# A change to a kernel

A Trainium2 kernel in raw Bass. Each change is traced through the code before it is run; then its result is given, and at the end why.

## The inputs

From the reference program:

~~~python
kernel_name = 'mk_vit_tower_d1_tok_img512_r4_ed41d7'
~~~

The reference program's inputs, by name, type and shape:

~~~text
x: float32 [64, 2, 104, 104]
L0_tok_gamma: float32 [10, 104, 104]
L0_tok_beta: float32 [10, 104, 104]
L0_tok_W: float32 [128, 10, 8, 8]
L0_tok_b: float32 [128]
L0_attn_Wqkv: float32 [1536, 128]
L0_attn_Wout: float32 [128, 512]
L0_attn_bout: float32 [128]
L0_attn_proj: float32 [64, 64]
L0_ffn_Wg: float32 [128, 8]
L0_ffn_W: float32 [8, 128, 512]
L0_ffn_V: float32 [8, 128, 512]
L0_ffn_W2: float32 [8, 512, 128]
~~~

## The kernel

This version passes the check below. Parts that the changes do not touch are left out, as marked.

~~~python
from contextlib import ExitStack
import numpy as np
# ... lines 3 to 8 stand in the diff
ACT = mybir.ActivationFunctionType
AX_X = mybir.AxisListType.X
B, C, S = 64, 2, 104
PATCH, HALF = 8, 4
NP1 = S // PATCH
NP2 = NP1 + 1
TOK = NP1 * NP1
D = 128
HEADS, DH, NF = 8, 64, 64
F, E = 512, 8
NTOK = B * TOK
GI = 8
NG = B // GI
R0, R1 = GI * NP1, GI * NP2
PW = S + 2 * HALF
NPAIR = B // 2
PT = 2 * TOK
CH = 85
# ... lines 27 to 29 left out
TT = 256
NT = (2 * NTOK) // TT + E
RW = D + 2
QS = DH ** -0.5
# ... lines 34 to 40 left out
def constants():
    c = np.zeros((128, NCONST), np.float32)
    def seg(k):
        return c[:, SEG[k][0]:SEG[k][1]]
# ... lines 45 to 48 left out
    seg("sel0")[:R1, :R0] = (p[:R1, None] // NP2 == np.arange(R0)[None] // NP1) / NSTAT
    edge = ((p % NP2 == 0) | (p % NP2 == NP2 - 1)).astype(np.float32)
    seg("wab")[:, 0] = 5 - 2 * edge
# ... lines 52 to 57 stand in the diff
    for ch in (0, 2):
        seg("dup")[CH - 1, 2 * ch:2 * ch + 2] = 100
    seg("tri")[:] = p[:, None] < p[None]
    seg("ones")[:] = 1
    for ch in range(4):
# ... lines 63 to 71 left out
def at_least(eng, sem, value):
    if not (isinstance(value, int) and value <= 0):
        eng.wait_ge(sem, value)
# ... lines 75 to 79 left out
def build(nc, x, gamma, beta, convw, convb, wqkv, wout, bout, proj, wg, ffw, ffv, ffw2, const, out):
    with ExitStack() as ctx:
        cst = ctx.enter_context(nc.sbuf_tensor("cst", [128, NCONST], F32))
        counts = ctx.enter_context(nc.sbuf_tensor("counts", [128, E], F32))
        sorted_rows = nc.dram_tensor("sorted_rows", [E * CAP + TT, RW], F32, kind="Internal").ap()
        bank = [ctx.enter_context(nc.psum_tensor(f"bank{i}", [128, 512], F32)) for i in range(8)]
        tokens(nc, x, gamma, beta, convw, convb, wqkv, wout, bout, proj, wg, const, out, cst, counts, sorted_rows, bank)
        experts(nc, ffw, ffv, ffw2, out, cst, counts, sorted_rows, bank)
def tokens(nc, x, gamma, beta, convw, convb, wqkv, wout, bout, proj, wg, const, out, cst, counts, sorted_rows, bank):
    with ExitStack() as ctx:
        def sb(name, shape, dt=F32):
            return ctx.enter_context(nc.sbuf_tensor(name, shape, dt))
        def sem(name):
            return ctx.enter_context(nc.semaphore(name))
# ... lines 94 to 100 stand in the diff
        nrm0 = sb("nrm0", [R0, NP1, D])
        nrm44 = sb("nrm44", [R1, NP2, D])
        colsum = sb("colsum", [R1, 4])
        part = sb("part", [R1, 4])
        imgstat = sb("imgstat", [R1, 2, 2])
        imgtmp = sb("imgtmp", [R1, 2])
        imgvar = sb("imgvar", [R1, 2])
        imgrstd = sb("imgrstd", [R1, 2])
# ... lines 109 to 130 stand in the diff
        mv = sb("mv", [CH, 2, 4, 2])
        rstd = sb("rstd", [CH, 2, 4])
        vare = sb("vare", [CH, 2, 4])
        logit = sb("logit", [CH, 4, E])
# ... lines 135 to 141 left out
        both = sb("both", [CH, 4, E])
        before = sb("before", [CH, 5, E])
        slots = sb("slots", [CH, 4, E])
        pslot = sb("pslot", [CH, 2, 4, E])
# ... lines 146 to 152 stand in the diff
        def s(name):
            if name not in S_:
                S_[name] = sem(name)
            return S_[name]
# ... lines 157 to 161 left out
        pj_raw = big[0:NF, o + 1152:o + 1280].rearrange("p (t d) -> p t d", t=2)
        pjT = big[:, o + 1280:o + 1408]
        woT = big[:, o + 1408:o + 2432].rearrange("p (j h n) -> p j h n", j=4, h=2)
# ... lines 165 to 170 stand in the diff
                for k in range(4):
                    step(4 * g + k, k, g, par, True, not (first and k < 1), not (first and k < 2),
# ... lines 173 to 177 left out
            group(NG - 1, fr=False, par=1)
            for k in range(3):
# ... lines 180 to 190 stand in the diff
        @block.sync
        def _(sp):
            sp.dma_start(cst[:], const).then_inc(s("small_in"), 16)
            sp.dma_start(wc_raw, convw.rearrange("e (g c) y x -> e g (c y x)", g=5)).then_inc(s("small_in"), 16)
            sp.dma_start(qkv_raw[:], wqkv.rearrange("(t j e) d -> e t j d", t=3, e=128)).then_inc(s("small_in"), 16)
            sp.dma_start(wo_raw, wout.rearrange("o (j e) -> o j e", j=4)).then_inc(s("small_in"), 16)
            for t in range(2):
                sp.dma_start(pj_raw[:, t], proj).then_inc(s("small_in"), 16)
            sp.dma_start(wg_sb[:], wg).then_inc(s("small_in"), 16)
            sp.dma_start(bout_sb[:], bout.rearrange("(d a) -> d a", a=1)).then_inc(s("small_in"), 16)
# ... lines 201 to 207 stand in the diff
                    img = x[bass.ds(GI * g + b, 1)].rearrange("b c y x -> (b c) y x")
                    sp.dma_start(raw0[NP1 * b:NP1 * (b + 1)], img.rearrange("c (y k) x -> y c k x", k=PATCH)
# ... lines 210 to 219 left out
            sp.wait_ge(s("pads_zero"), 1)
            load_group(0)
            sp.wait_ge(s("small_in"), 16 * NSMALL)
            pad = K("padrow").rearrange("p (a n) -> p a n", a=2)
            sp.dma_start(out[NTOK:NTOK + TT].rearrange("(a p) n -> p a n", a=2), pad[:, :, 0:D]).then_inc(s("pads_out"), 16)
            sp.dma_start(sorted_rows[E * CAP:E * CAP + TT].rearrange("(a p) n -> p a n", a=2), pad).then_inc(s("pads_out"), 16)
# ... lines 226 to 240 left out
        def _(pe):
# ... lines 242 to 246 left out
            def end(mm):
                mm.then_inc(s("setup_mm"), 1)
            pe.wait_ge(s("small_in"), 16 * NSMALL)
            o_ = begin()
# ... lines 251 to 253 left out
            o_ = begin()
            pe.transpose(o_[:, 0:128], wc_raw[:, 4], ident)
            end(pe.transpose(o_[:, 128:192], pj_raw.rearrange("p t d -> p (t d)"), ident[0:NF, 0:NF]))
            o_ = begin()
# ... lines 258 to 261 left out
            for t in range(2):
                o_ = begin()
# ... lines 264 to 268 left out
            for jj in range(2):
                o_ = begin()
# ... lines 271 to 274 left out
            for q in range(10):
                o_ = begin()
# ... lines 277 to 281 left out
            o_ = begin()
            for g in range(5):
                mm_ = pe.matmul(o_[:, 0:TOK], wct[:, g], bT[:, g].rearrange("p y x -> p (y x)"), start=(g == 0), stop=(g == 4))
            end(mm_)
# ... lines 286 to 298 stand in the diff
                    t = pe.transpose(bank[0][:, rows * i:rows * i + rows], src[:, px], ident[0:rows, 0:rows])
                t.then_inc(s("front_t"), 1)
            image_stats(0)
            for f in range(NPIECE):
                front_piece(0, f)
# ... lines 304 to 309 stand in the diff
                    for q in range(5):
                        t = pe.matmul(bank[1][:, 0:PT], wct[:, q],
# ... lines 312 to 335 stand in the diff
                    for ch in range(4):
# ... lines 337 to 390 stand in the diff
                    for i in range(2):
                        for j in range(4):
                            t = pe.matmul(bank[7][:, TOK * i:TOK * i + TOK], mm[:, pc, i, j, 0:D],
                                          qf[:, pc, j, TOK * i:TOK * i + TOK], start=(j == 0), stop=(j == 3))
                    t.then_inc(s("out_done"), 1)
                if b:
                    if a:
                        pe.wait_ge(s("h1_ready"), n + 1)
                    pe.wait_ge(s("k_exp"), 4 * mb + 4)
                    context(pb, 1, bank[1])
                    pe.wait_ge(s("g_copied"), 2 * mb + 1)
                    context_out(0, 0)
                if c:
# ... lines 404 to 409 stand in the diff
                    t.then_inc(s("h2t_done"), 1)
# ... lines 411 to 429 stand in the diff
                    t = pe.matmul(o_[:, :], xtok[0:r, p, 2 * i + h], kf[0:r, 2 * i + h], start=(h == 0), stop=(h == 1))
                t.then_inc(s("g_done"), 1)
            def context_out(i, jj):
                o_ = bank[(6, 1)[jj]]
# ... lines 434 to 437 left out
                t.then_inc(s("m_done"), 1)
            steps(pe, step)
        @block.vector
        def _(ve):
            ve.memset(raw44[:], 0.0).then_inc(s("pads_zero"), 1)
# ... lines 443 to 450 stand in the diff
            ve.tensor_copy(wvo[:, :, D:], K("e127").rearrange("p (h g) -> p h g", h=HEADS)).then_inc(s("wvo_ready"), 1)
            item = [0]
# ... lines 453 to 456 left out
            def end(t):
                t.then_inc(s("setup_copied"), 1)
            o_ = begin()
            end(ve.tensor_copy(wct[:, 0:4].rearrange("p g k -> p (g k)"), o_[:, :]))
            o_ = begin()
# ... lines 462 to 465 left out
            o_ = begin()
            for h in range(2):
# ... lines 468 to 481 stand in the diff
                               raw[:, C * g:C * g + C].rearrange("p c k (x i) -> p (c k) x i", i=PATCH)
                               ).then_inc(s("affine_patched"), 1)
            patch_affine(0)
            patch_affine(1)
            for g in range(5):
                o_ = begin()
                end(ve.tensor_copy(gam[:, g], o_[:, 0:TOK].rearrange("p (x y) -> p x y", x=NP1)))
                patch_affine(g + 2)
            for g in range(5):
                o_ = begin()
# ... lines 492 to 494 left out
            o_ = begin()
            end(ve.tensor_scalar(cbeta[:], o_[:, 0:TOK], convb_sb[:, 0:1], None, ALU.add))
            ve.wait_ge(s("setup_copied"), item[0])
            def image_parts(G):
                ve.wait_ge(s("colsum_ready"), 4 * (G + 1))
                sums = colsum[:].rearrange("p (s e) -> p e s", e=2)
                ve.tensor_scalar(part[:, 2:4], sums[:, 0], K("wab")[0:R1, 0:1], None, ALU.mult).then_inc(s("part_a"), 1)
                ve.wait_ge(s("part_a"), G + 1)
                at_least(ve, s("imgstat_done"), G)
                ve.scalar_tensor_tensor(out=part[:, 0:2], in0=sums[:, 1], scalar=K("wab")[0:R1, 1:2], in1=part[:, 2:4],
# ... lines 505 to 511 stand in the diff
                ve.tensor_tensor(imgvar[:], imgstat[:, :, 1], imgtmp[:], ALU.subtract).then_inc(s("imgvar_ready"), 1)
            def image_norm(G):
                ve.wait_ge(s("imgrstd_ready"), G + 1)
# ... lines 515 to 521 left out
            def front_piece(G, f, par):
                kind, px0, w = PIECES[f]
                ve.wait_ge(s("front_t"), NPIECE * G + f + 1)
                n_ = NP1 if kind == 0 else NP2
                src = bank[0][:, 0:GI * n_ * w].rearrange("p (x b y) -> p x b y", x=w, b=GI)
                for q, dy, dx in ([(0, 0, 0)] if kind == 0 else [(1, 1, 0), (2, 1, 1), (3, 0, 0), (4, 0, 1)]):
                    lo, hi = max(px0 - dx, 0), min(px0 + w - dx, NP1)
                    if lo >= hi:
                        continue
                    i0 = lo + dx - px0
                    dst = patches[:, par, q].rearrange("p b (y x) -> p x b y", y=NP1)
                    t = ve.tensor_tensor(dst[:, lo:hi], src[:, i0:i0 + hi - lo, :, dy:dy + NP1],
                                         gam[:, q, lo:hi].unsqueeze(2).to_broadcast([128, hi - lo, GI, NP1]), ALU.mult)
                t.then_inc(s("front_evac"), 1)
# ... lines 536 to 544 left out
            for f in range(NPIECE):
                front_piece(0, f, 0)
            def step(n, k, g, par, a, b, c, d, fr):
# ... lines 548 to 611 stand in the diff
                    for ch in range(4):
# ... lines 613 to 629 stand in the diff
                ve.wait_ge(s("topi_ready"), m + 1)
                ve.tensor_tensor(topf[:], topi[:, :, 0:2], K("dup")[0:CH].rearrange("p (c j) -> p c j", c=4), ALU.add
                                 ).then_inc(s("topf_ready"), 1)
                ve.wait_ge(s("topf_ready"), m + 1)
                for j in range(2):
                    t = ve.tensor_tensor(pick[:, j], K("iota8")[0:CH].unsqueeze(1).to_broadcast([CH, 4, E]),
                                         topf[:, :, j:j + 1].to_broadcast([CH, 4, E]), ALU.is_equal)
                t.then_inc(s("pick_ready"), 1)
                ve.wait_ge(s("pick_ready"), m + 1)
                ve.tensor_tensor(both[:], pick[:, 0], pick[:, 1], ALU.add).then_inc(s("both_ready"), 1)
                ve.wait_ge(s("both_ready"), m + 1)
                for ch in range(4):
                    ve.tensor_tensor(before[:, ch + 1], before[:, ch], both[:, ch], ALU.add).then_inc(s("before_step"), 1)
                    if ch < 3:
                        ve.wait_ge(s("before_step"), 4 * m + ch + 1)
                ve.wait_ge(s("before_step"), 4 * m + 4)
            def place(m, p, scattered):
                ve.wait_ge(s("egap_ready"), m + 1)
                ve.tensor_scalar(esum[:], egap[:], 1.0, None, ALU.add).then_inc(s("esum_ready"), 1)
                ve.wait_ge(s("esum_ready"), m + 1)
                ve.reciprocal(xrow[:, p, 0, :, D], esum[:]).then_inc(s("w0_ready"), 1)
# ... lines 651 to 661 stand in the diff
                ve.tensor_reduce(slotf[:], pslot[:], AX_X, ALU.add).then_inc(s("slotf_ready"), 1)
                ve.wait_ge(s("slotf_ready"), m + 1)
# ... lines 664 to 667 left out
        def _(ac):
            edges = sb("edges", [R1, C * PATCH, 2, HALF])
            edge_out = sb("edge_out", [R1, C * PATCH, 2, HALF])
            def image_sums(G):
                at_least(ac, s("front_t"), NPIECE * G)
                at_least(ac, s("norm_done"), 2 * G)
                at_least(ac, s("part_ready"), G)
                ac.wait_ge(s("raw_in"), 16 * NRAW * (G + 1))
# ... lines 676 to 726 stand in the diff
            def root(dst, src, tmp, eps, half, start, v_done, r_done, turn):
                po.tensor_scalar(tmp, src, eps, 1.0, ALU.add, ALU.mult).then_inc(v_done, 1)
                po.wait_ge(v_done, turn + 1)
                po.tensor_tensor(dst, tmp, half, ALU.pow).then_inc(r_done, 1)
            def image_root(G):
                wait_alone(po, setup_met, (s("imgvar_ready"), G + 1), (s("norm_done"), 2 * G))
                root(imgrstd[:], imgvar[:], imgeps[:], 1e-7, K("mhalf")[0:R1, 0:2], 0, s("imgeps_ready"), s("imgrstd_ready"), G)
# ... lines 734 to 736 left out
            def step(n, k, g, par, a, b, c, d, fr):
                mb, mc, md = n - 1, n - 2, n - 3
                pb, pc, pd = (k + 1) % 2, k % 2, (k + 1) % 2
# ... lines 740 to 747 stand in the diff
                    for ch in range(4):
# ... lines 749 to 752 left out
                if c:
                    wait_alone(po, setup_met, (s("ln2_mv"), 4 * (mc + 1)), (s("ln2_x"), mc))
                    root(rstd[:, 1], mv[:, 1, :, 1], vare[:, 1], 1e-5, K("mhalf")[0:CH], 0, s("ln2_vare"), s("ln2_rstd"), mc)
                    wait_alone(po, setup_met, (s("ln2_x"), mc + 1), (s("tok_next"), mc))
                    po.tensor_copy(xrow[:, pc, 1, :, 0:D], xrow[:, pc, 0, :, 0:D]).then_inc(s("row_ready"), 1)
                    for j in range(2):
# ... lines 759 to 764 stand in the diff
def experts(nc, ffw, ffv, ffw2, out, cst, counts, sorted_rows, bank):
    with ExitStack() as ctx:
        def sb(name, shape, dt=F32):
            return ctx.enter_context(nc.sbuf_tensor(name, shape, dt))
        def K(k):
            return cst[:, SEG[k][0]:SEG[k][1]]
# ... lines 771 to 788 left out
        xT = sb("xT_e", [128, 2, TT])
# ... lines 790 to 795 left out
        def s(name):
            if name not in S_:
                S_[name] = ctx.enter_context(nc.semaphore(name))
            return S_[name]
# ... lines 800 to 940 left out
        def _(po):
# ... lines 942 to 947 left out
            def add(t, p):
# ... lines 949 to 978 left out
~~~

## The check

Each version is built for the chip and then run in the instruction-level simulator with its race detector on. The run must end, and the outputs must be finite and agree with the reference within bounds. A version can fail by a data race, a semaphore race, a deadlock, NaN or inf, wrong values, a read of memory that it has not written, or a refusal by the build. The simulator fills memory that was never written with NaN and refuses most reads of bytes that still belong to an earlier tile. The race detector takes semaphore waits and drains, with what follows from them, as order. Queue order serves between TensorE's matmuls and transposes, except in the row-tile case below; on another engine it does not order a compute instruction's write after an earlier compute instruction's read, whatever the distance. It also counts as data races, when nothing orders them, two engines on one PSUM bank and 32-partition quadrant, reads included; two matmuls from different row tiles of one tiling mode into one bank and quadrant; and two Pool instructions in which different Q7 cores both read or both write the same 16 partitions, the cores being counted from each operand's start partition. A wait on an engine's compute instruction covers its earlier compute instructions. Most reads of SBUF or PSUM bytes last written under another tensor's name are refused, padding included.

## Change 1, to the kernel above

~~~diff
--- before.py
+++ after.py
@@ -3,6 +3,7 @@
 import concourse.bass as bass
 from concourse import mybir
 F32 = mybir.dt.float32
+F32R = mybir.dt.float32r
 U32 = mybir.dt.uint32
 I32 = mybir.dt.int32
 ALU = mybir.AluOpType
@@ -52,6 +53,7 @@
     seg("wab")[:, 1] = edge - 2
     for h in range(HEADS):
         seg("selr")[h, h * NF:(h + 1) * NF] = 1
+        seg("selr")[32 + h, h * NF:(h + 1) * NF] = 1
         seg("e127")[D - 1, h * HEADS + h] = 1
     seg("iota8")[:] = np.arange(8)
     seg("iotacap")[:] = np.arange(8) * CAP
@@ -94,7 +96,6 @@
         def K(k):
             return cst[:, SEG[k][0]:SEG[k][1]]
         ident, ones, tri = K("ident"), K("ones"), K("tri")
-        selr = K("selr").rearrange("p (j f) -> p j f", j=4)
         patches = sb("patches", [128, 2, 5, GI, TOK])
         raw0 = sb("raw0", [R0, C, PATCH, S])
         raw44 = sb("raw44", [R1, C, PATCH, PW])
@@ -109,22 +110,30 @@
         gam = sb("gam", [128, 5, NP1, NP1])
         cbeta = sb("cbeta", [128, TOK])
         wct = sb("wct", [128, 5, D])
-        wqp = sb("wqp", [128, HEADS * NF])
-        wkp = sb("wkp", [128, HEADS * NF])
+        wqp = sb("wqp", [128, 2, HEADS * NF], F32R)
+        wkp = sb("wkp", [128, 2, HEADS * NF], F32R)
+        pick_head = sb("pick_head", [40, 4, 128], F32R)
         wvo = sb("wvo", [128, HEADS, D + HEADS])
         wg_sb = sb("wg_sb", [128, E])
         bout_sb = sb("bout_sb", [128, 1])
         convb_sb = sb("convb_sb", [128, 1])
         h1T = sb("h1T", [128, 4, PT])
         xtok = sb("xtok", [CH, 2, 4, D])
-        xT = sb("xT", [128, 2, PT])
-        qf = sb("qf", [128, 2, 4, PT])
-        kf = sb("kf", [CH, 4, HEADS * NF])
-        gT = sb("gT", [128, 2, HEADS * NF])
-        mm = sb("mm", [128, 2, 2, 4, D + HEADS])
+        xT = sb("xT", [128, 2, 2, 384], F32R)
+        attn = sb("attn", [128, 8 * PT + 6 * HEADS * NF + 16 * (D + HEADS) + 8 * D])
+        taken = [0]
+        def piece(width, rows=128):
+            taken[0] += width
+            return attn[0:rows, taken[0] - width:taken[0]]
+        qf = piece(8 * PT).rearrange("p (s j t) -> p s j t", s=2, j=4)
+        kf = piece(4 * HEADS * NF, CH).rearrange("p (c n) -> p c n", c=4)
+        gT = piece(2 * HEADS * NF).rearrange("p (i n) -> p i n", i=2)
+        mm = piece(16 * (D + HEADS)).rearrange("p (s i j n) -> p s i j n", s=2, i=2, j=4)
+        h2 = piece(8 * D, CH).rearrange("p (s c n) -> p s c n", s=2, c=4)
+        braw = attn[0:NP1, 0:5 * C * PATCH * S].rearrange("p (c k x) -> p c k x", c=5 * C, k=PATCH)
         dsum = sb("dsum", [HEADS, PT])
         rden = sb("rden", [HEADS, PT])
-        h2 = sb("h2", [CH, 2, 4, D])
+        rparts = sb("rparts", [40, PT], F32R)
         xrow = sb("xrow", [CH, 2, 2, 4, RW])
         x2T = sb("x2T", [128, PT])
         bns = sb("bns", [CH, 2, 4, 6])
@@ -146,7 +155,7 @@
         slotf = sb("slotf", [CH, 2, 4])
         sloti = sb("sloti", [CH, 2, 2, 4], U32)
         tokid = sb("tokid", [CH, 4])
-        braw = sb("braw", [NP1, 5 * C, PATCH, S])
+        zeros = sb("zeros", [128, 384])
         big = patches[:].rearrange("p s g b t -> p (s g b t)")
         graw = big[0:NP1, 0:5 * C * PATCH * S].rearrange("p (c k x) -> p c k x", c=5 * C, k=PATCH)
         S_ = {}
@@ -165,6 +174,9 @@
         bT = big[:, o + 2432:o + 3277].rearrange("p (g y x) -> p g y x", g=5, y=NP1)
         wv_c = big[:, o + 3277:o + 3789].rearrange("p (j d) -> p j d", j=4)
         qkv_raw = sb("qkv_raw", [128, 3, 4, D])
+        image_sum = bank[0][0:R1, 0:4]
+        logits = bank[6][:, 0:4 * E]
+        ranks = bank[2][:, 0:5 * E]
         block = ctx.enter_context(nc.Block())
         def steps(eng, step):
             def group(g, first=False, fr=True, par=0):
@@ -180,11 +192,11 @@
                 step(NPAIR + k, k, NG, 0, False, k < 1, k < 2, True, False)
         def pairs(n):
             return min(n, NPAIR) if isinstance(n, int) else n
+        def pairs4(n):
+            return 4 * pairs(n)
         PIECES = [(0, 0, 4), (0, 4, 4), (0, 8, 4), (0, 12, 1), (1, 0, 4), (1, 4, 4), (1, 8, 4), (1, 12, 2)]
         NPIECE = len(PIECES)
-        TURN = {0: [], 1: [0, 1, 2], 2: [3, 4, 5], 3: [6, 7]}
-        def pieces_by(g, k, fr):
-            return NPIECE * (g + 1) + (TURN[k][-1] + 1 if TURN[k] else 0) if fr else NPIECE * NG
+        TURN = {0: [], 1: [], 2: [0, 1, 2, 3], 3: [4, 5, 6, 7]}
         NRAW = 3 * GI + 4
         NSMALL = 10
         setup_met = (s("small_in"), 16 * NSMALL)
@@ -201,7 +213,7 @@
             sp.dma_start(convb_sb[:], convb.rearrange("(d a) -> d a", a=1)).then_inc(s("small_in"), 16)
             sp.dma_start(tokid[:], const[0:CH, SEG["tok"][0]:SEG["tok"][1]]).then_inc(s("small_in"), 16)
             sp.dma_start(graw, gamma.rearrange("c (y k) x -> y c k x", k=PATCH)).then_inc(s("gamma_in"), 16)
-            sp.dma_start(braw[:], beta.rearrange("c (y k) x -> y c k x", k=PATCH)).then_inc(s("beta_in"), 16)
+            sp.dma_start(braw, beta.rearrange("c (y k) x -> y c k x", k=PATCH)).then_inc(s("beta_in"), 16)
             def load_group(g):
                 at_least(sp, s("norm_done"), 2 * g)
                 for b in range(GI):
@@ -286,13 +298,16 @@
             pe.wait_ge(s("setup_copied"), item[0])
             def image_stats(G):
                 pe.wait_ge(s("part_ready"), G + 1)
-                pe.matmul(bank[0][0:R1, 504:506], K("sel44")[0:R1], part[:, 0:2], start=True, stop=True)
-                pe.matmul(bank[0][0:R1, 506:508], K("sel0")[0:R1], part[:, 0:2], start=True, stop=True
+                at_least(pe, s("front_evac"), NPIECE * G)
+                pe.matmul(image_sum[:, 0:2], K("sel44")[0:R1], part[:, 0:2], start=True, stop=True)
+                pe.matmul(image_sum[:, 2:4], K("sel0")[0:R1], part[:, 0:2], start=True, stop=True
                           ).then_inc(s("imgstat_done"), 1)
             def front_piece(G, f):
                 kind, px0, w = PIECES[f]
                 pe.wait_ge(s("norm_done"), 2 * (G + 1))
                 at_least(pe, s("front_evac"), NPIECE * G + f)
+                if f == 0:
+                    pe.wait_ge(s("imgstat_read"), G + 1)
                 src, rows = ((nrm0, R0), (nrm44, R1))[kind]
                 for i in range(w):
                     px = px0 + i
@@ -304,6 +319,33 @@
             def step(n, k, g, par, a, b, c, d, fr):
                 mb, mc, md = n - 1, n - 2, n - 3
                 pb, pc, pd = (k + 1) % 2, k % 2, (k + 1) % 2
+                def front(i):
+                    if fr and len(TURN[k]) > i:
+                        front_piece(g + 1, TURN[k][i])
+                def broadcast(j):
+                    pe.matmul(bank[(7, 1)[j % 2]][:, 0:PT], pick_head[:, j], rparts[:], start=True, stop=True
+                              ).then_inc(s("bc_done"), 1)
+                def k_tokens(j):
+                    lo = (j // 2) * TOK + (j % 2) * (CH - 1)
+                    products(bank[4 + j % 2][:, :], lambda a_: xT[:, pb, a_, lo:lo + 128], lambda a_: wkp[:, a_]
+                             ).then_inc(s("k_mm"), 1)
+                def q_feature(j):
+                    products(bank[4 + j % 2][:, 0:PT], lambda a_: wqp[:, a_, 128 * j:128 * j + 128],
+                             lambda a_: xT[:, pb, a_, 0:PT]).then_inc(s("q_mm"), 1)
+                if b:
+                    pe.wait_ge(s("xT_low"), mb + 1)
+                    at_least(pe, s("k_exp"), 4 * mb)
+                    for j in range(2):
+                        q_feature(j)
+                if c:
+                    pe.wait_ge(s("m_evac"), 4 * (mc + 1))
+                    pe.wait_ge(s("q_exp"), 4 * (mc + 1))
+                    at_least(pe, s("attn_added"), mc)
+                    for i in range(2):
+                        for j in range(4):
+                            t = pe.matmul(bank[7][0:HEADS, TOK * i:TOK * i + TOK], mm[:, pc, i, j, D:],
+                                          qf[:, pc, j, TOK * i:TOK * i + TOK], start=(j == 0), stop=(j == 3))
+                    t.then_inc(s("d8_done"), 1)
                 if a:
                     pe.wait_ge(s("front_evac"), NPIECE * (g + 1))
                     at_least(pe, s("m_evac"), 4 * (n - 1))
@@ -312,24 +354,14 @@
                                       patches[:, par, q, 2 * k:2 * k + 2].rearrange("p b t -> p (b t)"),
                                       start=(q == 0), stop=(q == 4))
                     t.then_inc(s("conv_done"), 1)
-                if c:
-                    pe.wait_ge(s("m_evac"), 4 * (mc + 1))
-                    pe.wait_ge(s("q_exp"), 4 * (mc + 1))
-                    at_least(pe, s("attn_added"), mc)
-                    for i in range(2):
-                        for j in range(4):
-                            t = pe.matmul(bank[7][0:HEADS, TOK * i:TOK * i + TOK], mm[:, pc, i, j, D:],
-                                          qf[:, pc, j, TOK * i:TOK * i + TOK], start=(j == 0), stop=(j == 3))
-                    t.then_inc(s("d8_done"), 1)
+                if b:
+                    for j in range(2, 4):
+                        pe.wait_ge(s("q_exp"), 4 * mb + j - 1)
+                        q_feature(j)
                 if d:
                     pe.wait_ge(s("ln2_x"), md + 1)
-                    pe.wait_ge(s("xT_copied"), pairs(n))
+                    pe.wait_ge(s("xT_low"), pairs(n))
                     transpose_tokens(lambda ch, r: xrow[0:r, pd, 0, ch, 0:D], s("x2t_done"))
-                if b:
-                    pe.wait_ge(s("xT_copied"), mb + 1)
-                    at_least(pe, s("k_exp"), 4 * mb)
-                    for j in range(2):
-                        q_feature(mb, pb, j)
                 if a:
                     pe.wait_ge(s("h1_ready"), n + 1)
                     at_least(pe, s("h2_copied"), n - 2)
@@ -337,54 +369,53 @@
                         lo = (ch // 2) * TOK + (ch % 2) * (CH - 1)
                         t = pe.transpose(bank[2][0:CH, D * ch:D * ch + D], h1T[:, k, lo:lo + CH], ident)
                     t.then_inc(s("h1t_done"), 1)
-                if b:
-                    for j in range(2, 4):
-                        pe.wait_ge(s("q_exp"), 4 * mb + j - 1)
-                        q_feature(mb, pb, j)
-                if fr:
-                    at_least(pe, s("rank_read"), n - 3)
-                    if k == 0:
-                        image_stats(g + 1)
-                    for f in TURN[k]:
-                        front_piece(g + 1, f)
+                front(0)
                 if d:
                     pe.wait_ge(s("x2T_copied"), md + 1)
-                    pe.wait_ge(s("front_evac"), pieces_by(g, k, fr))
-                    if fr and k == 0:
-                        pe.wait_ge(s("imgstat_read"), g + 2)
+                    at_least(pe, s("m_evac"), pairs4(mb))
                     for ch in range(4):
                         lo = (ch // 2) * TOK + (ch % 2) * (CH - 1)
-                        t = pe.matmul(bank[0][0:CH, E * ch:E * ch + E], x2T[:, lo:lo + CH], wg_sb[:], start=True, stop=True)
+                        t = pe.matmul(logits[0:CH, E * ch:E * ch + E], x2T[:, lo:lo + CH], wg_sb[:], start=True, stop=True)
                     t.then_inc(s("logit_done"), 1)
                 if c:
                     pe.wait_ge(s("rden_ready"), mc + 1)
-                for j in range(4):
-                    if c:
-                        if j:
-                            pe.wait_ge(s("qn_done"), 4 * mc + j)
-                        pe.matmul(bank[7][:, 0:PT], selr[0:HEADS, j], rden[:], start=True, stop=True).then_inc(s("bc_done"), 1)
-                    if b:
-                        if j < 2:
-                            pe.wait_ge(s("q_exp"), 4 * mb + 3 + j)
-                        else:
-                            pe.wait_ge(s("k_exp"), 4 * mb + j - 1)
-                        lo = (j // 2) * TOK + (j % 2) * (CH - 1)
-                        pe.matmul(bank[4 + j % 2][0:CH, :], xT[:, pb, lo:lo + CH], wkp[:], start=True, stop=True
-                                  ).then_inc(s("k_mm"), 1)
+                    broadcast(0)
+                    if a:
+                        pe.wait_ge(s("h1_ready"), n + 1)
+                    broadcast(1)
+                if b:
+                    for j in range(2):
+                        pe.wait_ge(s("q_exp"), 4 * mb + 3 + j)
+                        k_tokens(j)
+                front(1)
+                if b:
+                    for j in range(2, 4):
+                        pe.wait_ge(s("k_exp"), 4 * mb + j - 1)
+                        k_tokens(j)
+                if c:
+                    for j in range(2, 4):
+                        pe.wait_ge(s("qn_done"), 4 * mc + j - 1)
+                        broadcast(j)
+                if b:
+                    pe.wait_ge(s("x_ones"), mb + 1)
+                    pe.wait_ge(s("k_exp"), 4 * mb + 2)
+                    at_least(pe, s("m_evac"), 4 * mb)
+                    if d:
+                        pe.wait_ge(s("logit_read"), md + 1)
+                    context(pb, 0, bank[6])
                 if a:
                     pe.wait_ge(s("ln1_x"), n + 1)
                     at_least(pe, s("x2T_copied"), n - 2)
                     transpose_tokens(lambda ch, r: xtok[0:r, pc, ch], s("xt_done"))
-                if b:
-                    pe.wait_ge(s("x_ones"), mb + 1)
-                    pe.wait_ge(s("k_exp"), 4 * mb + 2)
-                    at_least(pe, s("m_evac"), 4 * mb)
-                    context(pb, 0, bank[6])
+                front(2)
                 if d:
                     pe.wait_ge(s("before_step"), 4 * (md + 1))
-                    pe.wait_ge(s("logit_read"), md + 1)
-                    pe.matmul(bank[0][:, 0:5 * E], ones[0:CH], before[:].rearrange("p c e -> p (c e)"), start=True, stop=False)
-                    pe.matmul(bank[0][:, 0:4 * E], tri[0:CH], both[:].rearrange("p c e -> p (c e)"), start=False, stop=True
+                    if a:
+                        pe.wait_ge(s("ln1_x"), n + 1)
+                    else:
+                        pe.wait_ge(s("h2_copied"), n - 2)
+                    pe.matmul(ranks[:, :], ones[0:CH], before[:].rearrange("p c e -> p (c e)"), start=True, stop=False)
+                    pe.matmul(ranks[:, 0:4 * E], tri[0:CH], both[:].rearrange("p c e -> p (c e)"), start=False, stop=True
                               ).then_inc(s("rank_done"), 1)
                 if c:
                     pe.wait_ge(s("qn_done"), 4 * mc + 4)
@@ -404,6 +435,8 @@
                     pe.wait_ge(s("attn_added"), mc + 1)
                     if a:
                         pe.wait_ge(s("ln1_x"), n + 1)
+                    if d:
+                        pe.wait_ge(s("rank_read"), md + 1)
                     for ch in range(4):
                         lo = (ch // 2) * TOK + (ch % 2) * (CH - 1)
                         t = pe.transpose(bank[2][0:CH, D * ch:D * ch + D], h1T[:, (k + 2) % 4, lo:lo + CH], ident)
@@ -411,19 +444,24 @@
                 if b:
                     pe.wait_ge(s("g_copied"), 2 * mb + 2)
                     context_out(0, 1)
+                front(3)
+                if fr and k == 1:
+                    image_stats(g + 1)
+                if b:
                     pe.wait_ge(s("m_evac"), 4 * mb + 1)
                     context_out(1, 0)
                     pe.wait_ge(s("m_evac"), 4 * mb + 2)
                     context_out(1, 1)
+            def products(o_, left, right):
+                pe.matmul(o_, left(0), right(0), start=True, stop=False)
+                pe.matmul(o_, left(0), right(1), start=False, stop=False)
+                return pe.matmul(o_, left(1), right(0), start=False, stop=True)
             def transpose_tokens(src, done):
                 for ch in range(4):
                     r = HALF_ROWS[ch % 2]
                     lo = (ch // 2) * TOK + (ch % 2) * (CH - 1)
                     t = pe.transpose(bank[3][:, lo:lo + r], src(ch, r), ident[0:r, 0:r])
                 t.then_inc(done, 1)
-            def q_feature(m, p, j):
-                pe.matmul(bank[4 + j % 2][:, 0:PT], wqp[:, 128 * j:128 * j + 128], xT[:, p], start=True, stop=True
-                          ).then_inc(s("q_mm"), 1)
             def context(p, i, o_):
                 for h in range(2):
                     r = HALF_ROWS[h]
@@ -443,8 +481,16 @@
             ve.memset(pjT, 0.0).then_inc(s("setup_zero"), 1)
             ve.memset(woT, 0.0).then_inc(s("setup_zero"), 1)
             ve.memset(before[:], 0.0).then_inc(s("setup_zero"), 1)
+            ve.memset(zeros[:], 0.0).then_inc(s("setup_zero"), 1)
             ve.wait_ge(s("small_in"), 16 * NSMALL)
-            ve.wait_ge(s("setup_zero"), 3)
+            ve.wait_ge(s("setup_zero"), 4)
+            ve.tensor_copy(rparts[:], zeros[0:40, 0:PT])
+            for p in range(2):
+                for a_ in range(2):
+                    t = ve.tensor_copy(xT[:, p, a_], zeros[:])
+            t.then_inc(s("parts_zero"), 1)
+            ve.wait_ge(s("parts_zero"), 1)
+            ve.tensor_copy(pick_head[:], K("selr")[0:40].rearrange("p (j f) -> p j f", j=4))
             for j in range(4):
                 t = ve.tensor_scalar(wv_c[:, j], qkv_raw[:, 2, j], qkv_raw[:, 2, j, D - 1:D], None, ALU.subtract)
             t.then_inc(s("wv_centred"), 1)
@@ -468,14 +514,19 @@
                 t = ve.tensor_copy(woT[64 * h:64 * h + 64, :, h], o_[64 * h:64 * h + 64, :].rearrange("p (j n) -> p j n", j=4))
             end(t)
             o_ = begin()
-            end(ve.tensor_scalar(wqp[:], o_[:, :], QS, None, ALU.mult))
+            ve.tensor_scalar(wqp[:, 0], o_[:, :], QS, None, ALU.mult).then_inc(s("high_weights"), 1)
+            ve.wait_ge(s("high_weights"), 1)
+            end(ve.scalar_tensor_tensor(out=wqp[:, 1], in0=o_[:, :], scalar=QS, in1=wqp[:, 0].bitcast(F32),
+                                        op0=ALU.mult, op1=ALU.subtract))
             o_ = begin()
-            end(ve.tensor_copy(wkp[:], o_[:, :]))
+            ve.tensor_copy(wkp[:, 0], o_[:, :]).then_inc(s("high_weights"), 1)
+            ve.wait_ge(s("high_weights"), 2)
+            end(ve.tensor_tensor(wkp[:, 1], o_[:, :], wkp[:, 0].bitcast(F32), ALU.subtract))
             for jj in range(2):
                 o_ = begin()
                 end(ve.tensor_copy(wvo[:, 4 * jj:4 * jj + 4, 0:D], o_[:, :].rearrange("p (h n) -> p h n", h=4)))
             def patch_affine(q):
-                raw, g = ((graw, q), (braw[:], q - 5))[q // 5]
+                raw, g = ((graw, q), (braw, q - 5))[q // 5]
                 if q % 5 == 0:
                     ve.wait_ge(s(("gamma_in", "beta_in")[q // 5]), 16)
                 ve.tensor_copy((nrm0, nrm44)[q % 2][0:NP1, 0:NP1].rearrange("p x (k i) -> p k x i", i=PATCH),
@@ -505,7 +556,7 @@
                                         op0=ALU.mult, op1=ALU.add).then_inc(s("part_ready"), 1)
             def image_var(G):
                 ve.wait_ge(s("imgstat_done"), G + 1)
-                ve.tensor_copy(imgstat[:], bank[0][0:R1, 504:508].rearrange("p (l s) -> p l s", l=2)).then_inc(s("imgstat_read"), 1)
+                ve.tensor_copy(imgstat[:], image_sum[:, :].rearrange("p (l s) -> p l s", l=2)).then_inc(s("imgstat_read"), 1)
                 ve.wait_ge(s("imgstat_read"), G + 1)
                 ve.tensor_tensor(imgtmp[:], imgstat[:, :, 0], imgstat[:, :, 0], ALU.mult).then_inc(s("mean_squared"), 1)
                 ve.wait_ge(s("mean_squared"), G + 1)
@@ -548,64 +599,72 @@
                 mb, mc, md = n - 1, n - 2, n - 3
                 pb, pc, pd = (k + 1) % 2, k % 2, (k + 1) % 2
                 half = lambda off: 2 * g + (k + off) // 2
+                def front(i):
+                    if fr and len(TURN[k]) > i:
+                        if TURN[k][i] == 0:
+                            at_least(ve, s("conv_done"), 4 * g)
+                        front_piece(g + 1, TURN[k][i], 1 - par)
+                def normalise(j):
+                    ve.wait_ge(s("bc_done"), 4 * mc + j + 1)
+                    ve.tensor_tensor(qf[:, pc, j], qf[:, pc, j], bank[(7, 1)[j % 2]][:, 0:PT], ALU.mult).then_inc(s("qn_done"), 1)
+                if c:
+                    ve.wait_ge(s("d8_done"), mc + 1)
+                    ve.tensor_scalar(dsum[:], bank[7][0:HEADS, 0:PT], 1e-6, None, ALU.add).then_inc(s("dsum_ready"), 1)
+                    ve.wait_ge(s("dsum_ready"), mc + 1)
+                    ve.reciprocal(rden[:], dsum[:]).then_inc(s("rden_whole"), 1)
+                    ve.wait_ge(s("rden_whole"), mc + 1)
+                    ve.tensor_copy(rparts[0:HEADS], rden[:]).then_inc(s("rden_high"), 1)
+                    ve.wait_ge(s("rden_high"), mc + 1)
+                    ve.tensor_tensor(rparts[32:32 + HEADS], rden[:], rparts[0:HEADS].bitcast(F32), ALU.subtract
+                                     ).then_inc(s("rden_ready"), 1)
                 if a:
                     ve.wait_ge(s("conv_done"), n + 1)
                     at_least(ve, s("h2t_done"), n - 3)
                     ve.tensor_tensor(h1T[:, k].rearrange("p (b t) -> p b t", b=2),
                                      bank[1][:, 0:PT].rearrange("p (b t) -> p b t", b=2),
                                      cbeta[:].unsqueeze(1).to_broadcast([128, 2, TOK]), ALU.add).then_inc(s("h1_ready"), 1)
-                if c:
-                    ve.wait_ge(s("d8_done"), mc + 1)
-                    ve.tensor_scalar(dsum[:], bank[7][0:HEADS, 0:PT], 1e-6, None, ALU.add).then_inc(s("dsum_ready"), 1)
-                    ve.wait_ge(s("dsum_ready"), mc + 1)
-                    ve.reciprocal(rden[:], dsum[:]).then_inc(s("rden_ready"), 1)
-                if fr and k == 0:
-                    image_parts(g + 1)
-                if a:
                     ve.wait_ge(s("h1t_done"), n + 1)
                     norm_stats(lambda ch: bank[2][0:CH, D * ch:D * ch + D], 0, n, s("ln1_bn"), s("ln1_mv"))
+                if d:
+                    best(md)
+                if c:
+                    normalise(0)
+                    normalise(1)
+                front(0)
+                if a:
                     ve.wait_ge(s("ln1_rstd"), n + 1)
                     at_least(ve, s("g_done"), 2 * (n - 1))
                     for ch in range(4):
                         t = ve.tensor_scalar(xtok[:, pc, ch], bank[2][0:CH, D * ch:D * ch + D], mv[:, 0, ch, 0:1],
                                              rstd[:, 0, ch:ch + 1], ALU.subtract, ALU.mult)
                     t.then_inc(s("ln1_x"), 1)
-                if fr:
-                    if k == 0:
-                        image_var(g + 1)
-                    if k == 1:
-                        at_least(ve, s("conv_done"), 4 * g)
-                    for f in TURN[k]:
-                        front_piece(g + 1, f, 1 - par)
                 if d:
                     choose(md)
                 if c:
-                    for j in range(4):
-                        ve.wait_ge(s("bc_done"), 4 * mc + j + 1)
-                        ve.tensor_tensor(qf[:, pc, j], qf[:, pc, j], bank[7][:, 0:PT], ALU.mult).then_inc(s("qn_done"), 1)
+                    normalise(2)
+                    normalise(3)
+                front(1)
+                if fr and k == 1:
+                    image_parts(g + 1)
                 if d:
                     place(md, pd, 128 * half(-3))
+                if a:
+                    ve.wait_ge(s("xt_done"), n + 1)
+                    ve.memset(xtok[:, pc, :, D - 1:D], 1.0).then_inc(s("x_ones"), 1)
+                    ve.wait_ge(s("xT_high"), n + 1)
+                    ve.tensor_tensor(xT[:, pc, 1, 0:PT], bank[3][:, 0:PT], xT[:, pc, 0, 0:PT].bitcast(F32), ALU.subtract
+                                     ).then_inc(s("xT_low"), 1)
+                front(2)
                 if c:
                     ve.wait_ge(s("out_done"), mc + 1)
                     ve.scalar_tensor_tensor(out=h1T[:, (k + 2) % 4], in0=bank[7][:, 0:PT], scalar=bout_sb[:, 0:1],
                                             in1=h1T[:, (k + 2) % 4], op0=ALU.add, op1=ALU.add).then_inc(s("attn_added"), 1)
-                if b:
-                    at_least(ve, s("out_done"), mb - 1)
-                    for f in range(4):
-                        ve.wait_ge(s("m_done"), 4 * mb + f + 1)
-                        i, jj = f // 2, f % 2
-                        ve.tensor_copy(mm[:, pb, i, 2 * jj:2 * jj + 2],
-                                       bank[(6, 1)[jj]][:, 0:2 * (D + HEADS)].rearrange("p (j n) -> p j n", j=2)
-                                       ).then_inc(s("m_evac"), 1)
-                        if a and f == 0:
-                            ve.wait_ge(s("xt_done"), n + 1)
-                            ve.memset(xtok[:, pc, :, D - 1:D], 1.0).then_inc(s("x_ones"), 1)
-                elif a:
-                    ve.wait_ge(s("xt_done"), n + 1)
-                    ve.memset(xtok[:, pc, :, D - 1:D], 1.0).then_inc(s("x_ones"), 1)
-                if c:
                     ve.wait_ge(s("h2_copied"), mc + 1)
                     norm_stats(lambda ch: h2[:, pc, ch], 1, mc, s("ln2_bn"), s("ln2_mv"))
+                front(3)
+                if fr and k == 1:
+                    image_var(g + 1)
+                if c:
                     ve.wait_ge(s("ln2_rstd"), mc + 1)
                     at_least(ve, s(f"scattered{pc}"), 128 * half(-2))
                     at_least(ve, s("x2t_done"), mc - 1)
@@ -613,17 +672,17 @@
                         t = ve.tensor_scalar(xrow[:, pc, 0, ch, 0:D], h2[:, pc, ch], mv[:, 1, ch, 0:1],
                                              rstd[:, 1, ch:ch + 1], ALU.subtract, ALU.mult)
                     t.then_inc(s("ln2_x"), 1)
-                if fr and k == 0:
+                if fr and k == 1:
                     image_norm(g + 1)
-            def choose(m):
-                p = None
+            def best(m):
                 ve.wait_ge(s("logit_done"), m + 1)
-                ve.tensor_copy(logit[:], bank[0][0:CH, 0:4 * E].rearrange("p (c e) -> p c e", c=4)).then_inc(s("logit_read"), 1)
+                ve.tensor_copy(logit[:], logits[0:CH, :].rearrange("p (c e) -> p c e", c=4)).then_inc(s("logit_read"), 1)
                 wait_alone(ve, setup_met, (s("logit_read"), m + 1))
                 for ch in range(4):
                     ve.max(top[:, ch], logit[:, ch]).then_inc(s("top_ready"), 1)
                 ve.wait_ge(s("top_ready"), 4 * m + 4)
                 ve.tensor_tensor(gap[:], top[:, :, 1], top[:, :, 0], ALU.subtract).then_inc(s("gap_ready"), 1)
+            def choose(m):
                 for ch in range(4):
                     t = ve.max_index(topi[:, ch], top[:, ch], logit[:, ch])
                 t.then_inc(s("topi_ready"), 1)
@@ -651,11 +710,11 @@
                 ve.wait_ge(s("w0_ready"), m + 1)
                 ve.tensor_tensor(xrow[:, p, 1, :, D], egap[:], xrow[:, p, 0, :, D], ALU.mult).then_inc(s("w1_ready"), 1)
                 ve.wait_ge(s("rank_done"), m + 1)
-                ranks = bank[0][:, 0:5 * E].rearrange("p (c e) -> p c e", c=5)
-                ve.tensor_tensor(slots[:], ranks[0:CH, 0:4], K("iotacap")[0:CH].unsqueeze(1).to_broadcast([CH, 4, E]), ALU.add
+                rank = ranks[:, :].rearrange("p (c e) -> p c e", c=5)
+                ve.tensor_tensor(slots[:], rank[0:CH, 0:4], K("iotacap")[0:CH].unsqueeze(1).to_broadcast([CH, 4, E]), ALU.add
                                  ).then_inc(s("slots_ready"), 1)
-                ve.tensor_copy(counts[:], ranks[:, 4]).then_inc(s("counts_ready"), 1)
-                ve.tensor_copy(before[0:1, 0], ranks[0:1, 4]).then_inc(s("rank_read"), 1)
+                ve.tensor_copy(counts[:], rank[:, 4]).then_inc(s("counts_ready"), 1)
+                ve.tensor_copy(before[0:1, 0], rank[0:1, 4]).then_inc(s("rank_read"), 1)
                 ve.wait_ge(s("slots_ready"), m + 1)
                 ve.tensor_tensor(pslot[:], slots[:].unsqueeze(1).to_broadcast([CH, 2, 4, E]), pick[:], ALU.mult).then_inc(s("pslot_ready"), 1)
                 ve.wait_ge(s("pslot_ready"), m + 1)
@@ -676,51 +735,69 @@
                 rows = raw44[:].rearrange("p c k x -> p (c k) x")
                 for e_, lo in ((0, HALF), (1, S)):
                     ac.activation(edges[:, :, e_], rows[:, :, lo:lo + HALF], ACT.Copy).then_inc(s("edges_ready"), 1)
-                ac.activation(nrm44[:].rearrange("p x n -> p (x n)"), raw44[:].rearrange("p c k x -> p (c k x)"), ACT.Copy, accum_out=colsum[:, 0:1]).then_inc(s("colsum_ready"), 1)
+                ac.activation(nrm44[:].rearrange("p x n -> p (x n)"), raw44[:].rearrange("p c k x -> p (c k x)"), ACT.Copy,
+                              accum_out=colsum[:, 0:1]).then_inc(s("colsum_ready"), 1)
                 ac.wait_ge(s("edges_ready"), 2 * (G + 1))
                 ac.activation(edge_out[:], edges[:], ACT.Copy, accum_out=colsum[:, 1:2]).then_inc(s("colsum_ready"), 1)
+            def image_squares(G):
                 ac.wait_ge(s("colsum_ready"), 4 * G + 2)
-                ac.activation(nrm44[:].rearrange("p x n -> p (x n)"), raw44[:].rearrange("p c k x -> p (c k x)"), ACT.Square, accum_out=colsum[:, 2:3]).then_inc(s("colsum_ready"), 1)
+                ac.activation(nrm44[:].rearrange("p x n -> p (x n)"), raw44[:].rearrange("p c k x -> p (c k x)"), ACT.Square,
+                              accum_out=colsum[:, 2:3]).then_inc(s("colsum_ready"), 1)
                 ac.activation(edge_out[:], edges[:], ACT.Square, accum_out=colsum[:, 3:4]).then_inc(s("colsum_ready"), 1)
             ac.wait_ge(s("setup_mm"), 17)
             image_sums(0)
+            image_squares(0)
             def step(n, k, g, par, a, b, c, d, fr):
                 mb, mc, md = n - 1, n - 2, n - 3
                 pb, pc, pd = (k + 1) % 2, k % 2, (k + 1) % 2
+                def m_copy(f):
+                    i, jj = f // 2, f % 2
+                    ac.wait_ge(s("m_done"), 4 * mb + f + 1)
+                    ac.copy(mm[:, pb, i, 2 * jj:2 * jj + 2],
+                            bank[(6, 1)[jj]][:, 0:2 * (D + HEADS)].rearrange("p (j n) -> p j n", j=2)).then_inc(s("m_evac"), 1)
+                if b:
+                    at_least(ac, s("out_done"), mb - 1)
+                    for j in range(4):
+                        ac.wait_ge(s("q_mm"), 4 * mb + j + 1)
+                        ac.activation(qf[:, pb, j], bank[4 + j % 2][:, 0:PT], ACT.Exp).then_inc(s("q_exp"), 1)
                 if d:
                     ac.wait_ge(s("x2t_done"), md + 1)
                     at_least(ac, s("logit_done"), md)
                     ac.copy(x2T[:], bank[3][:, 0:PT]).then_inc(s("x2T_copied"), 1)
-                if b:
-                    at_least(ac, s("out_done"), mb - 1)
-                    for j in range(4):
-                        ac.wait_ge(s("q_mm"), 4 * mb + j + 1)
-                        ac.activation(qf[:, pb, j], bank[4 + j % 2][:, 0:PT], ACT.Exp).then_inc(s("q_exp"), 1)
-                if fr and k == 0:
+                if fr and k == 1:
                     image_sums(g + 1)
+                if b:
+                    at_least(ac, s("g_done"), 2 * mb)
+                    for ch in range(4):
+                        ac.wait_ge(s("k_mm"), 4 * mb + ch + 1)
+                        ac.activation(kf[:, ch], bank[4 + ch % 2][0:CH, :], ACT.Exp).then_inc(s("k_exp"), 1)
                 if d:
                     ac.wait_ge(s("gap_ready"), md + 1)
                     at_least(ac, s("w1_ready"), md)
                     ac.activation(egap[:], gap[:], ACT.Exp).then_inc(s("egap_ready"), 1)
-                if b:
-                    at_least(ac, s("g_done"), 2 * mb)
-                    for ch in range(4):
-                        ac.wait_ge(s("k_mm"), 4 * mb + ch + 1)
-                        ac.activation(kf[:, ch], bank[4 + ch % 2][0:CH, :], ACT.Exp).then_inc(s("k_exp"), 1)
+                if fr and k == 1:
+                    image_squares(g + 1)
+                if b:
+                    at_least(ac, s("m_done"), 4 * mb)
+                    ac.wait_ge(s("g_done"), 2 * mb + 1)
+                    ac.copy(gT[:, 0], bank[6][:, :]).then_inc(s("g_copied"), 1)
                 if a:
                     ac.wait_ge(s("xt_done"), n + 1)
                     at_least(ac, s("k_mm"), 4 * (n - 1))
-                    ac.copy(xT[:, pc], bank[3][:, 0:PT]).then_inc(s("xT_copied"), 1)
-                if b:
-                    at_least(ac, s("m_done"), 4 * mb)
-                    for i in range(2):
-                        ac.wait_ge(s("g_done"), 2 * mb + i + 1)
-                        ac.copy(gT[:, i], bank[(6, 1)[i]][:, :]).then_inc(s("g_copied"), 1)
+                    ac.copy(xT[:, pc, 0, 0:PT], bank[3][:, 0:PT]).then_inc(s("xT_high"), 1)
+                if b:
+                    ac.wait_ge(s("g_done"), 2 * mb + 2)
+                    ac.copy(gT[:, 1], bank[1][:, :]).then_inc(s("g_copied"), 1)
+                    at_least(ac, s("out_done"), mb - 1)
+                    m_copy(0)
                 if c:
                     ac.wait_ge(s("h2t_done"), mc + 1)
                     at_least(ac, s(f"h2_out{pc}"), 64 * (2 * g + (k - 2) // 2))
                     at_least(ac, s("ln2_x"), mc - 1)
                     ac.copy(h2[:, pc].rearrange("p c n -> p (c n)"), bank[2][0:CH, :]).then_inc(s("h2_copied"), 1)
+                if b:
+                    for f in range(1, 4):
+                        m_copy(f)
             steps(ac, step)
         @block.gpsimd
         def _(po):
@@ -740,8 +817,6 @@
                 if a:
                     wait_alone(po, setup_met, (s("ln1_mv"), 4 * (n + 1)), (s("ln1_x"), n))
                     root(rstd[:, 0], mv[:, 0, :, 1], vare[:, 0], 1e-5, K("mhalf")[0:CH], 0, s("ln1_vare"), s("ln1_rstd"), n)
-                if fr and k == 0:
-                    image_root(g + 1)
                 if d:
                     wait_alone(po, setup_met, (s("sloti_ready"), md + 1), (s("w1_ready"), md + 1),
                                (s("row_ready"), 3 * (md + 1)))
@@ -759,6 +834,8 @@
                         po.tensor_copy(xrow[:, pc, j, :, D + 1], tokid[:]).then_inc(s("row_ready"), 1)
                     wait_alone(po, setup_met, (s("row_ready"), 3 * (mc + 1)))
                     po.tensor_scalar(tokid[:], tokid[:], float(PT), 1.0, ALU.add, ALU.mult).then_inc(s("tok_next"), 1)
+                if fr and k == 1:
+                    image_root(g + 1)
             steps(po, step)
             for q in range(2):
                 po.wait_ge(s(f"scattered{q}"), NPAIR // 2 * 128)
~~~

### Trace

1. The hunks in order.
- `F32R` is defined, and `selr` rows 32..39 repeat the head selector.
- `wqp`, `wkp`, `xT` gain a high/low axis in F32R. `pick_head`, `rparts`, `zeros` are new.
- `qf`, `kf`, `gT`, `mm`, `h2` become pieces of one tensor `attn`, and `braw` aliases its start.
- `image_sum` is bank 0 columns 0:4, `logits` bank 6 columns 0:32, `ranks` bank 2 columns 0:40.
- `TURN` moves the front pieces to k=2,3, and the image work moves to k=1.
- The PE step is reordered, q/k products take three matmuls, and `broadcast` alternates banks 7 and 1.
- VectorE setup zeroes `rparts` and `xT`, fills `pick_head` and splits the weights.
- The VectorE step is reordered with `xT_low`, `rden_whole`, `rden_high`, `best`.
- ScalarE takes over the `m_evac` copies and raises `xT_high`.
- Pool's `image_root` moves to the end of the step.

2. Shapes. TOK=169, PT=338, CH=85. `attn` is 2704+3072+2176+1024=8976 floats and `braw` needs 10·8·104=8320, which fits. `k_tokens` has lo up to 253, and 253+128=381 ≤ 384, with columns 338..383 zeroed at setup. The removed separate tensors (8976 plus 8320 floats) outweigh the additions: `xT` +860, weights +1024, `pick_head` 512, `rparts` 338, `zeros` 384. Space shrinks.

3. Operands. `ve.tensor_tensor(rparts[32:32 + HEADS], rden[:], rparts[0:HEADS].bitcast(F32), ...)` has both SBUF inputs at partition 0, so the refusal that the Trainium skill's page "VectorE: DVE Perf Modes" gives for inputs with differing start partitions does not apply. The other splits have one PSUM input each. F32R matmuls pair F32R with F32R. Whether the builder checks how an F32R operand was produced is not printed, and the Trainium skill does not say. All of them come from engine writes with F32R outputs.

4. Setup order. The `rparts` zero copy precedes the last `xT` copy that raises `parts_zero`, and VectorE waits on it, which covers both. `pick_head` precedes later `setup_copied` increments, and PE waits `setup_copied` ≥ item[0]. Is `braw` read before `attn` is overwritten? The writers of `attn` are ScalarE copies gated on PE step semaphores. The beta `patch_affine` calls come before the final `cbeta` `end(...)`, so the same PE wait closes it.

5. Bank 0. `image_stats(G)` waits `front_evac` ≥ 8G. Piece 0 waits `imgstat_read` ≥ G+1, and later pieces wait `front_evac` ≥ 8G+f. Both statistics matmuls are single groups on disjoint columns. For g=0, k=1, VectorE runs `image_parts(1)`, PE runs `image_stats(1)`, then `image_var(1)`, Pool's root, `image_norm(1)`, all inside step 1. The pieces at k=2 then find `norm_done` = 4.

6. Bank 6, logits. Step n=5: mb=4, and the wait is `m_evac` ≥ 16, all copies of pair 3 from step 4. The last bank 6 readers are the `gT[:, 0]` copy, `m_copy(0)` and `m_copy(2)`, all earlier on ScalarE. At n=33, mb=32 gives 128, and at n=34 `pairs4(33)` = 128, the final count. `context(pb, 0, bank[6])` waits `logit_read` ≥ md+1. At n=3 that is 1, raised by `best(0)`.

7. Bank 1, in PE order: conv(n), `broadcast(1)`, `broadcast(3)`, `context(pb,1)`, two `context_out`.
- Conv waits `m_evac` ≥ 4(n−1), the copies of step n−1. Its own reads of bank 1 by `normalise(3)` in step n−1 were covered by that step's `qn_done` ≥ 4mc+4.
- `broadcast(1)` waits `h1_ready` ≥ n+1 when a holds.
- Without a (n=32, 33), does it overwrite bank 1 under `m_copy(3)` of the prior step? At n=32 logits ran first with `m_evac` ≥ 4·31=124, all of step 31. At n=33 it is 128, also from the d8 wait `4*(mc+1)`. Ordered.
- `broadcast(3)` waits `qn_done` ≥ 4mc+2, after `normalise(1)`.
- `context(pb,1)` follows the `qn_done` ≥ 4mc+4 wait. At n=1 c is false and `h1_ready` ≥ 2 serves.
- `context_out(0,1)` waits `g_copied` ≥ 2mb+2, and `(1,1)` waits `m_evac` ≥ 4mb+2.

8. Bank 7. d8 waits `attn_added` ≥ mc, `broadcast(0)` waits `rden_ready`, which follows the `dsum` read, and `broadcast(2)` waits `qn_done` ≥ 4mc+1. VectorE rewrites `rparts` after `d8_done`, a PE instruction later than the previous broadcasts. `rden` rewritten at the next step is ordered after its readers through `rden_ready` → PE → `d8_done`.

9. Bank 2, order: h1t, ranks, h2t. h1t at n=4 waits `h2_copied` ≥ 2, the copy of step 3, whose h2t waited `rank_read` ≥ 1, so the rank reads are covered. Ranks wait `ln1_x` ≥ n+1, or `h2_copied` ≥ n−2 in the tail: n=32 gives 30 = mc of step 31 plus 1, and n=34 gives 32, the final count. `rank_read` is the last bank 2 read in `place`.

10. Bank 3 and `xT`. x2t waits `xT_low` ≥ pairs(n), covering both readers, since `xT_low` waits `xT_high`. xt waits `x2T_copied` ≥ n−2. ScalarE and VectorE read bank 3 in sequence through `xT_high`. The `x2T` copy follows `x2t_done`. Both `xT` writes follow `xt_done` ≥ n+1, later on PE than the products that read that slot in step n−1.

11. Banks 4 and 5. q 0,1 wait `k_exp` ≥ 4mb, q 2,3 wait `q_exp` ≥ 4mb+1, 4mb+2, k 0,1 wait 4mb+3, 4mb+4, and k 2,3 wait `k_exp` ≥ 4mb+1, 4mb+2. Each names the previous reader of that bank.

12. Same-engine hazards on VectorE. `best(md)` rewrites `logit` and `top`, read by `choose(md−1)`. VectorE itself waited `topi_ready` there. `gap` is rewritten after `place(md−1)` waited `egap_ready`. `max_index` follows the `top_ready` wait. `before[0:1, 0]` written in `place(m−1)` is read in `choose(m)`: h2t waited `rank_read`, and `logit_done` ≥ m+1 comes later on PE. On ScalarE, `image_squares` keeps the `colsum_ready` ≥ 4G+2 wait before rewriting `nrm44` and `edge_out`.

13. Deadlock in a middle step. PE `front(0)` needs the previous piece's evacuation. VectorE `front(0)` comes after `best` and `normalise(1)`, which need only PE work before `front(1)`. PE `front(1)` waits for it, then k 2,3 and broadcasts 2,3 feed `normalise(2,3)` before VectorE `front(1)`. PE `front(2)` needs only that. `place` needs `rank_done`, after PE `front(2)`, and `egap_ready`, which ScalarE raises after k exps issued earlier. `xT_high` follows the `gT[:,0]` copy, whose `context` precedes xt. h2t needs `attn_added` and `rank_read`, both reachable. At k=1 `image_parts` needs `image_squares`, ahead of ScalarE's g copies and dependent on loads, earlier PE work and VectorE increments that come before `image_parts`. Pool's `image_root` follows the ln2 rows, while `image_var` precedes VectorE's `ln2_rstd` wait and `image_norm` follows `ln2_x`. No cycle appears.

14. Values. High·high + high·low + low·high recovers the product up to low·low. `pick_head` rows 0..7 and 32..39 add the two `rden` parts, and rows 8..31 of `rparts` hold zeros. k rows 85..127 are never read.

15. Weighing. No printed line leaves an access unordered or a wait unmet. The riskiest new access is `broadcast(1)` into bank 1 in the tail steps, closed by `at_least(pe, s("m_evac"), pairs4(mb))` before the logits. The remaining risk is a build rule on F32R operands. The version is expected to pass.

Verdict before the run: it passes the check (chance of passing: 66 in 100).

### Result

The version passed the check.

## Why change 1 passed

A near version failed with a data race:

~~~text
PsumBankConflict: PSUM bank conflict (core 0): PE WRITE(bank7) and the earlier DVE READ(bank7) both use PSUM bank 7, partitions 0-31, and nothing orders them: the earlier instruction is DVE instruction #109 and engine PE is only synchronized with DVE instructions through #108.
Prior Instruction I-3572 : DVE TensorCopy wait:S[imgstat_done]>=2 out=[dt.float32@imgstat_set:[[4, 112], [1, 4]]] in=[dt.float32@bank7_set+416:[[512, 112], [1, 4]]]  update:S[imgstat_read]++1
[cut]
~~~

From that version to this one (the hunks that bear on the fault; 5 others are left out):

~~~diff
--- before.py
+++ after.py
@@ -175,7 +175,7 @@
         wv_c = big[:, o + 3277:o + 3789].rearrange("p (j d) -> p j d", j=4)
         qkv_raw = sb("qkv_raw", [128, 3, 4, D])
-        logits = bank[7][:, 344:344 + 4 * E]
-        ranks = bank[7][:, 376:376 + 5 * E]
-        image_sum = bank[7][0:R1, 416:420]
+        image_sum = bank[0][0:R1, 0:4]
+        logits = bank[6][:, 0:4 * E]
+        ranks = bank[2][:, 0:5 * E]
         block = ctx.enter_context(nc.Block())
         def steps(eng, step):
@@ -297,4 +299,5 @@
             def image_stats(G):
                 pe.wait_ge(s("part_ready"), G + 1)
+                at_least(pe, s("front_evac"), NPIECE * G)
                 pe.matmul(image_sum[:, 0:2], K("sel44")[0:R1], part[:, 0:2], start=True, stop=True)
                 pe.matmul(image_sum[:, 2:4], K("sel0")[0:R1], part[:, 0:2], start=True, stop=True
@@ -304,4 +307,6 @@
                 pe.wait_ge(s("norm_done"), 2 * (G + 1))
                 at_least(pe, s("front_evac"), NPIECE * G + f)
+                if f == 0:
+                    pe.wait_ge(s("imgstat_read"), G + 1)
                 src, rows = ((nrm0, R0), (nrm44, R1))[kind]
                 for i in range(w):
~~~

The change is most exposed where the three small PSUM results share banks with larger users. The checker counts two engines on one bank and 32-partition quadrant as a race whatever the columns, and the Trainium skill's page "PSUM — Partial Sum Buffer" gives the same bank × quadrant rule for trn2.

The near version put `image_sum` at `bank[7][0:R1, 416:420]`. Its message names VectorE's copy into `imgstat` (I-3572, `imgstat_done` ≥ 2, group 1, which is step n=1 in this version's order) against a later PE write to bank 7. The write is not printed. It is likely the d8 matmul `bank[7][0:HEADS, ...]` at n=2, whose waits (`m_evac` ≥ 4, `q_exp` ≥ 4, `attn_added` ≥ 0 skipped) do not name `imgstat_read`.

This version uses `image_sum = bank[0][0:R1, 0:4]`. `at_least(pe, s("front_evac"), NPIECE * G)` keeps the statistics matmuls behind the last evacuation, and `pe.wait_ge(s("imgstat_read"), G + 1)` at `f == 0` keeps the next transpose behind the copy. `logits` in bank 6 is fenced by `pairs4(mb)` and `logit_read` ≥ md+1. `ranks` in bank 2 is fenced by `ln1_x` or `h2_copied`, and `rank_read`. The near version had `logits` and `ranks` in bank 7 too, but the printed part of its message names only the `image_sum` read, so it does not show whether they would race there.

The trace in hindsight. The forecast was right. Step 5 decided it by naming the two bank 0 waits, `front_evac` ≥ 8G and `imgstat_read` ≥ G+1, and steps 6 and 9 closed the banks of `logits` and `ranks`. Two sentences of the trace are wrong without changing its conclusions. Step 4 calls the writers of `attn` ScalarE copies, but VectorE's `normalise` also writes `qf`; its wait on `bc_done` puts it behind PE's `setup_copied` wait all the same. Step 2 counts 8976 floats as removed but leaves the new `attn` of 8976 floats out of the additions; the saving is the 8320 of `braw` against 3118 added. Step 15 ranked `broadcast(1)` in the tail as riskiest, while the near version broke at `image_sum`. The result settles the doubt of steps 3 and 15: the build accepts the F32R operands. It does not show how the chip rounds them. Step 4 (`begin`) and step 5 (`image_norm` raising `norm_done`) rested partly on left-out lines.

To carry over. When a small PSUM result is moved into spare columns of a bank that others use, list every PE write to that bank and quadrant and find the wait that orders each one against the small result's reader. Disjoint columns give no protection.
